# A change to a kernel

A Trainium2 kernel in raw Bass for eight cores. Each change is traced through the code before it is run; then its result is given, and at the end why.

## The inputs

From the reference program:

~~~python
kernel_name = 'mk_prb_d1_jaxref_2048_5a4065'
def setup_inputs(seed: int = 0):
    np.random.seed(seed)
    _w = jnp.asarray
    def _L0_attn_setup():
        import jax, jax.numpy as jnp
        import numpy as np
        NUM_HEADS = 16
        LN_EPS = 1e-05
        def _rope(x):
            S, D = (x.shape[-2], x.shape[-1])
            rot = D // 2
            inv_freq = 1.0 / 10000.0 ** (jnp.arange(0, rot, 2, dtype=jnp.float32) / rot)
            ang = jnp.arange(S, dtype=jnp.float32)[:, None] * inv_freq[None, :]
            ang = jnp.repeat(ang, 2, axis=-1)
            cos, sin = (jnp.cos(ang), jnp.sin(ang))
            xr, xp = (x[..., :rot], x[..., rot:])
            x1, x2 = (xr[..., 0::2], xr[..., 1::2])
            rot_half = jnp.stack((-x2, x1), axis=-1).reshape(xr.shape)
            xr = xr * cos + rot_half * sin
            return jnp.concatenate([xr, xp], axis=-1)
        key = jax.random.key(seed)
        k1, k2, k3 = jax.random.split(key, 3)
        B, S, D = (4, 2048, 2048)
        X = jax.random.normal(k1, (B, S, D), dtype=jnp.float32)
        ln_w = jnp.ones((D,), dtype=jnp.float32)
        ln_b = jnp.zeros((D,), dtype=jnp.float32)
        W_in = jax.random.normal(k2, (D, 3 * D), dtype=jnp.float32) * 0.02
        W_out = jax.random.normal(k3, (D, D), dtype=jnp.float32) * 0.02
        return {'X': X, 'ln_w': ln_w, 'ln_b': ln_b, 'W_in': W_in, 'W_out': W_out}
    _L0_attn_in = _L0_attn_setup()
    def _L0_ffn_setup():
        import jax, jax.numpy as jnp
        import numpy as np
        ZERO_POINT = 128.0
        def _dequant(wq, scale):
            return (wq.astype(jnp.float32) - ZERO_POINT) * scale[:, None]
        key = jax.random.key(seed)
        ks = jax.random.split(key, 7)
        H, I = (2048, 8192)
        B, S = (2, 2048)
        hidden_state = jax.random.normal(ks[0], (B, S, H), dtype=jnp.float32)
        gate_w = jax.random.randint(ks[1], (I, H), 0, 256, dtype=jnp.int32)
        up_w = jax.random.randint(ks[2], (I, H), 0, 256, dtype=jnp.int32)
        down_w = jax.random.randint(ks[3], (H, I), 0, 256, dtype=jnp.int32)
        gate_scale = jax.random.uniform(ks[4], (I,), dtype=jnp.float32) * 0.02
        up_scale = jax.random.uniform(ks[5], (I,), dtype=jnp.float32) * 0.02
        down_scale = jax.random.uniform(ks[6], (H,), dtype=jnp.float32) * 0.02
        return {'hidden_state': hidden_state, 'gate_w': gate_w, 'gate_scale': gate_scale, 'up_w': up_w, 'up_scale': up_scale, 'down_w': down_w, 'down_scale': down_scale}
    _L0_ffn_in = _L0_ffn_setup()
    _d = {
        "L0_attn_X": _L0_attn_in["X"],
        "L0_attn_ln_w": _L0_attn_in["ln_w"],
        "L0_attn_ln_b": _L0_attn_in["ln_b"],
        "L0_attn_W_in": _L0_attn_in["W_in"],
        "L0_attn_W_out": _L0_attn_in["W_out"],
        "L0_ffn_gate_w": _L0_ffn_in["gate_w"],
        "L0_ffn_gate_scale": _L0_ffn_in["gate_scale"],
        "L0_ffn_up_w": _L0_ffn_in["up_w"],
        "L0_ffn_up_scale": _L0_ffn_in["up_scale"],
        "L0_ffn_down_w": _L0_ffn_in["down_w"],
        "L0_ffn_down_scale": _L0_ffn_in["down_scale"],
    }
    _x0 = _d["L0_attn_X"]
    _d["L0_attn_X"] = jax.random.normal(jax.random.fold_in(jax.random.key(seed), 1), (4, 2048, 2048), dtype=_x0.dtype)
    del _x0
    return _d
~~~

## The kernel

This version passes the check below. Parts that the changes do not touch are left out, as marked.

~~~python
import math
from contextlib import ExitStack
import numpy as np
import ml_dtypes
import concourse.bass as bass
import concourse.mybir as mybir
from concourse.bass_utils import run_bass_kernel_spmd
F32 = mybir.dt.float32
BF16 = mybir.dt.bfloat16
AF = mybir.ActivationFunctionType
ALU = mybir.AluOpType
AX = mybir.AxisListType
BF = ml_dtypes.bfloat16
B, S, D, NH, DH, II = 4, 2048, 2048, 16, 128, 8192
ND = D // 128
NT = S // 128
NTO = 8
NI = II // 128
NJ = 64
SCALE = 1.0 / math.sqrt(DH)
EPS = 1e-5
# ... lines 22 to 34 left out
def plan_of(p):
# ... lines 36 to 40 left out
    total, done, steps = sum(w for w, _ in work), 0.0, [[] for _ in range(64)]
# ... lines 42 to 52 left out
for _i, _item in enumerate(_ORDER):
    FILL[2 + _i * 61 // len(_ORDER)].append(_item)
LATE = [8, 9, 10, 11, 0, 12, 1, 2, 13, 3, 4, 14, 5, 6, 15, 7] + list(range(16, 32))
WHOLE = [sum(_t >= 8 for _t in LATE[:_i + 1]) for _i in range(32)]
BEGUN = [_i + 1 - WHOLE[_i] for _i in range(32)]
PRODUCTS = [(1, 4), (3, 0), (0, 3), (4, 2), (2, 1), (5, 5), (6, 6)]
CASTS = [[[] for _ in range(64)] for _ in range(7)]
for _g in range(7):
    for _q in range(8):
        CASTS[_g][1 + 2 * _q].append(("w", 24 * (_g + 1) + 16 + _q))
        if _g < 6:
            CASTS[_g][17 + 2 * _q].append(("w", 24 * (_g + 2) + _q))
            CASTS[_g][41 + 2 * _q].append(("w", 24 * (_g + 2) + 8 + _q))
    for _q in range(10 if _g < 6 else 4):
        CASTS[_g][44 + 2 * _q].append(("o", 10 * _g + _q))
PARTS = [("w", _n) for _n in range(40)] + [_part for _steps in CASTS for _step in _steps for _part in _step]
RING = {_part: _i for _i, _part in enumerate(PARTS)}
# ... lines 70 to 75 left out
LAST = [3, 3, 3, 2]
BY_VECTOR = [(1, 3, 5, 7), (0, 1, 3, 5, 7, 9, 11, 13), (1, 4, 7, 10, 13), (1, 4, 7, 10, 13)]
# ... lines 78 to 84 stand in the diff
BLOCKS = [(2, 3), (0, 1, 3), (0, 2, 3), (0,)]
STEPS = 128
# ... lines 87 to 101 stand in the diff
    DONE += [(_t, 2 * _f + 1, 4 + _t) for _t in range(4)] + [(_t, 2 * _f, _t) for _t in range(4)]
# ... lines 103 to 110 stand in the diff
        d = {}
        def din(name, shape, dtype):
            d[name] = nc.dram_tensor(name, shape, dtype, kind="ExternalInput").ap()
        din("xb", [S, D], F32)
# ... lines 115 to 129 left out
        d["accs"] = nc.dram_tensor("accs", [NTO * 128, D], F32, kind="Internal").ap()
# ... lines 131 to 134 left out
        def at(name, shape, dtype, offset):
            return nc.alloc_sbuf_tensor_at(name, shape, dtype, offset=offset)
# ... lines 137 to 140 left out
        self.rstd = at("rstd_sb", [128, NT], F32, c + 2816)
        self.nmr = at("nmr_sb", [128, NT], F32, c + 2880)
        self.r1p = at("r1p", [128, NT], F32, c + 2944)
# ... lines 144 to 152 left out
        self.sqa = at("sqa", [128, NTO], F32, c + 5120)
        self.ln2 = at("ln2", [128, NTO], F32, c + 5248)
# ... lines 155 to 160 stand in the diff
        self.km = at("km", [128, 1], F32, c + 5664)
        self.biasc = [at(f"biasc{i}", [128, 2], F32, c + 5696 + 32 * i) for i in range(2)]
# ... lines 163 to 184 left out
        self.xt = [at(f"xt{t}", [128, D], F32, o) for t, o in enumerate(xt_at)]
        self.y = [at(f"y{i}", [128, D], BF16, o) for i, o in enumerate((124672, 202496, 218880, 222976))]
        self.ctxf = at("ctxf", [128, NH * 1024], BF16, a)
# ... lines 188 to 193 stand in the diff
        self.hres = [self.hall[0][:, i, :] for i in range(16)]
# ... lines 195 to 202 left out
        self.bc = [at(f"bc{i}", [128, 8, 512], BF16, 169728 + 8192 * k) for i, k in enumerate((0, 6, 2, 3, 4, 5, 1))]
        self.x1u = at("x1u", [128, 8, 512], BF16, 104192)
# ... lines 205 to 216 stand in the diff
        self.pj = b[0:2]
# ... lines 218 to 222 left out
        self.po = b[0:4]
        sem = lambda name: st.enter_context(nc.semaphore(name))
        self.s_const = [sem(f"s_const{i}") for i in range(5)]
        self.s_cs = [sem(f"s_cs{i}") for i in range(4)]
        self.s_vconst = sem("s_vconst")
# ... lines 228 to 246 left out
        self.s_ws = [sem(f"s_ws{i}") for i in range(2)]
# ... lines 248 to 257 left out
        self.s_ms = sem("s_ms")
# ... lines 259 to 269 left out
        self.s_poe = sem("s_poe")
        self.s_po = sem("s_po")
        self.s_pf = sem("s_pf")
        self.s_pp = sem("s_pp")
        self.s_poa = sem("s_poa")
# ... lines 275 to 280 stand in the diff
        self.s_pr = sem("s_pr")
        self.s_m = sem("s_m")
# ... lines 283 to 286 left out
        self.s_h = sem("s_h")
        self.s_hd = [sem(f"s_hd{i}") for i in range(2)]
        self.s_hb = [sem(f"s_hb{i}") for i in range(7)]
        self.s_ds = [sem(f"s_ds{i}") for i in range(2)]
# ... lines 291 to 305 stand in the diff
        self.nv = 0
# ... lines 307 to 309 left out
    def sync(self, e):
        d = self.d
        self.load_x(e, 0)
        for i, (name, dst) in enumerate([("lnwc", self.lnw), ("lnbc", self.lnb), ("idf", self.idf)]):
            e.dma_start(out=dst[:, :], in_=d[name][:, :]).then_inc(self.s_const[i], 16)
# ... lines 315 to 359 left out
        for i, (name, dst) in enumerate([("gscp", self.gsc), ("uscp", self.usc)]):
# ... lines 361 to 402 left out
        e.wait_ge(self.s_po, 16)
        self.load_wob(e, 3)
        for j in range(2, NJ):
# ... lines 406 to 408 left out
        for n in range(8):
            e.wait_ge(self.s_pr, NJ - 1 if n < 4 else NJ)
# ... lines 411 to 413 left out
        e.wait_ge(self.s_m, 7 * NJ)
        for i in range(2):
            self.load_h(e, i)
        e.wait_ge(self.s_h, 64)
# ... lines 418 to 427 stand in the diff
            self.load_raw(e, n)
        for i in range(12):
            e.wait_ge(self.s_st[i], 16 * (4 if 4 <= i < 8 else 2))
    def load_x(self, e, t):
        e.dma_start(out=self.xt[t][:, :], in_=self.d["xb"][t * 128:(t + 1) * 128, :]).then_inc(self.s_ldx[t], 16)
# ... lines 433 to 437 left out
    def load_part(self, e, part):
        i, (kind, n) = RING[part], part
        if i >= 4:
            before = PARTS[i - 4]
            if before[0] == "w":
                e.wait_ge(self.s_wc, before[1] + 1)
            else:
                self.store_part(e, before)
        src = (self.d["wip"][n // 8, :, n % 8 * 512:(n % 8 + 1) * 512] if kind == "w"
               else self.d["wop"][n // 16, :, n % 16 * 512:(n % 16 + 1) * 512])
        e.dma_start(out=self.wf32[i % 4][:, :], in_=src).then_inc(self.s_wl[i % 4], 16)
    def store_part(self, e, part):
        n = part[1]
        e.wait_ge(self.s_woc, n + 1)
        e.dma_start(out=self.d["wobs"][n // 16, :, n % 16 * 512:(n % 16 + 1) * 512], in_=self.wst[n % 2][:, :]
                    ).then_inc(self.s_ws[n % 2], 16)
    def load_turns(self, e, t):
        for name, dst in (("cosp", self.cos), ("sinp", self.sin)):
# ... lines 456 to 477 left out
    def load_wob(self, e, fg):
        for q in range(2):
            e.wait_ge(self.s_ws[q], 16 * 8 * (fg + 1))
        e.dma_start(out=self.wob[fg][:, :], in_=self.d["wobs"][fg, :, :]).then_inc(self.s_wob[fg], 16)
    def load_job(self, e, j):
        if j >= 2:
            e.wait_ge(self.s_pr, j - 1)
        src = self.d["ubp" if j % 2 else "gbp"][j // 2, :, :]
        e.dma_start(out=self.wr[j % 2][:, :], in_=src).then_inc(self.s_lw[j % 2], 16)
    def spill_h(self, e, p):
        if p < 30:
            e.wait_ge(self.s_h, 2 * p + 2)
            e.dma_start(out=self.d["hs"][p - 16, :, :], in_=self.hring[p % 2][:, :]).then_inc(self.s_hd[p % 2], 16)
    def load_h(self, e, i):
        e.dma_start(out=self.hback[i][:, :], in_=self.d["hs"][i, :, :]).then_inc(self.s_hb[i // 2], 16)
    def load_ds(self, e, q):
        e.dma_start(out=self.dsc[q % 2][:, :], in_=self.d["dsp"][q, :, :]).then_inc(self.s_ds[q % 2], 16)
# ... lines 495 to 501 stand in the diff
        self.first_tensor(e)
# ... lines 503 to 506 left out
    def first_tensor(self, e):
        e.wait_ge(self.s_const[2], 16)
        e.wait_ge(self.s_bs, 2)
        for _ in range(40):
# ... lines 511 to 590 left out
    def proj_tensor(self, e, p, i, c):
# ... lines 592 to 608 left out
        if c == ND - 1:
# ... lines 610 to 616 stand in the diff
        elif j >= 2:
# ... lines 618 to 622 left out
    def attn_tensor(self, e):
        for n in range(64 * 8):
# ... lines 625 to 633 left out
            e.matmul(self.psc[n % 2][:, :], self.k2[g % 2][:, hh * 2048 + kb * 128:hh * 2048 + (kb + 1) * 128],
                     self.q2[g % 2][:, hh * 1024 + qg * 512:hh * 1024 + qg * 512 + 512],
                     start=True, stop=True).then_inc(self.s_ms, 1)
# ... lines 637 to 690 left out
    def out_tensor(self, e):
# ... lines 692 to 703 left out
        for i in range(4, 32):
# ... lines 705 to 710 left out
            first = 14 if LATE[i] < 8 else 0
            for h in range(first, NH):
                self.outproj(e, i, h, first)
    def outproj(self, e, i, h, first):
        fg, tb = LATE[i] // NTO, LATE[i] % NTO
        m = e.matmul(self.po[i % 4][:, :], self.ctxf[:, h * 1024 + tb * 128:h * 1024 + (tb + 1) * 128],
                     self.wob[fg][:, h * 512:(h + 1) * 512], start=(h == first), stop=(h == NH - 1))
        if h == NH - 1:
            m.then_inc(self.s_po, 1)
    def gate_tensor(self, e):
        e.wait_ge(self.s_bc, 5)
        for j in range(NJ):
            e.wait_ge(self.s_pr, j + 1)
            for i, (w, b) in enumerate(PRODUCTS):
# ... lines 725 to 727 left out
                elif n < 4:
                    e.wait_ge(self.s_poe, WHOLE[28 + n])
                for c in range(8):
                    m = e.matmul(self.bank[n % 8][:, :], self.wc[j % 2][:, w * 1024 + c * 128:w * 1024 + (c + 1) * 128],
                                 self.bc[b][:, c, :], start=(c == 0), stop=(c == 7))
                m.then_inc(self.s_m, 1)
# ... lines 734 to 738 left out
            e.wait_ge(self.s_c, 6 * j + {1: 4, 3: 3, 4: 6}[i])
# ... lines 740 to 749 stand in the diff
                    e.wait_ge(self.s_hb[q], 32)
            for j, (first, _, rows) in enumerate(GROUPS[g]):
                for t in range(4):
# ... lines 753 to 761 stand in the diff
            if k < 15:
                m.then_inc(self.s_sp, 1)
    def rows_of(self, k, o, size):
        if k < 8:
            return self.hall[0][:, 2 * k:2 * k + 2, o:o + size]
        if k == 8:
            return self.hall[1][:, :, o:o + size]
        return self.hall[2][:, 2 * (k - 9):2 * (k - 9) + 2, o:o + size]
# ... lines 770 to 781 stand in the diff
            e.wait_ge(self.s_ed, 32 * f + 9 + t)
        else:
            e.wait_ge(self.s_ea, 12 * f + 9 + t)
    def left(self, e, i):
        if i % 16 == 15:
            e.wait_ge(self.s_pg, self.products(i // 16 + 1))
        else:
# ... lines 789 to 818 stand in the diff
        self.first_vector(e)
# ... lines 820 to 888 left out
    def turn_vector(self, e, p, r):
# ... lines 890 to 900 left out
        dst, size = (self.q2[p % 2], 1024) if kind[0] == "Q" else (self.k2[p % 2], 2048)
# ... lines 902 to 969 left out
    def scale_vector(self, e, u):
# ... lines 971 to 977 left out
        if g < 7:
            if g >= 2:
                e.wait_ge(self.s_cd[h % 2], 16 * (g - 1))
            dst, o = self.ctx[g % 2], h % 2 * 1024 + qg * 512
        else:
# ... lines 983 to 1003 stand in the diff
        for dst, one, two, op in ((2, x1t, x2u, ALU.add), (3, x1u, x2u, ALU.subtract), (4, x2t, x1t, ALU.subtract),
                                  (5, x1t, x1u, ALU.add), (6, x2t, x2u, ALU.add))[lo:hi]:
            e.tensor_tensor(self.bc[dst][:, :, :], one[:, :, :], two[:, :, :], op).then_inc(self.s_bc, 1)
    def prep_first(self, e, j):
        wr, wc = self.wr[j % 2], self.wc[j % 2]
        e.wait_ge(self.s_lw[j % 2], 16 * (j // 2 + 1))
        if j >= 2:
            e.wait_ge(self.s_m, 7 * (j - 1))
        self.vmark(e.tensor_scalar(wc[:, 0:2048], wr[:, 2048:4096], -128.0, None, ALU.add))
        self.vmark(e.tensor_scalar(wr[:, 0:2048], wr[:, 0:2048], -128.0, None, ALU.add))
        e.wait_ge(self.s_vself, self.nv)
        e.tensor_add(wc[:, 2048:4096], wr[:, 0:2048], wc[:, 0:2048])
    def prep_second(self, e, j):
        wr, wc = self.wr[j % 2], self.wc[j % 2]
        e.tensor_add(wc[:, 4096:5120], wc[:, 0:1024], wc[:, 1024:2048])
        e.tensor_tensor(wc[:, 5120:6144], wr[:, 1024:2048], wc[:, 0:1024], ALU.subtract)
        e.tensor_tensor(wc[:, 6144:7168], wr[:, 0:1024], wc[:, 1024:2048], ALU.subtract).then_inc(self.s_pr, 1)
    def gate_vector(self, e):
        for j in range(NJ):
            p = j // 2
            b, a, x = (self.bank[(7 * j + i) % 8] for i in (1, 3, 4))
            dst = self.su if j % 2 else self.sg[p % 2]
# ... lines 1026 to 1031 left out
            e.wait_ge(self.s_m, 7 * j + 2)
            if p >= 2 - j % 2:
                e.wait_ge(self.s_h, 2 * p if j % 2 else 2 * p - 2)
            e.tensor_add(c2t, b[:, :], self.sd[:, :]).then_inc(self.s_c, 1)
            if j + 1 < NJ:
                self.prep_second(e, j + 1)
            e.wait_ge(self.s_sn, 4 * j + 2)
            e.wait_ge(self.s_m, 7 * j + 4)
# ... lines 1040 to 1042 left out
            e.tensor_tensor(c2u, c2u, b[:, :], ALU.subtract).then_inc(self.s_c, 1)
            e.wait_ge(self.s_m, 7 * j + 5)
            e.tensor_add(c1u, x[:, :], self.scg[:, :]).then_inc(self.s_c, 1)
# ... lines 1046 to 1099 stand in the diff
                e.wait_ge(self.s_pg, base + t + 1)
                self.adds(e, at[4 + t], at[4 + t], b[t])
# ... lines 1102 to 1145 stand in the diff
    def scalar(self, e):
        self.first_scalar(e)
        self.attn_scalar(e)
        self.out_scalar(e)
# ... lines 1150 to 1156 stand in the diff
        e.wait_ge(self.s_const[0], 16)
        e.wait_ge(self.s_const[1], 16)
# ... lines 1159 to 1206 left out
    def scale_scalar(self, e, t):
        e.wait_ge(self.s_mv, ORD[t] + 1)
        self.amark(e.activation(self.lnv[:, t:t + 1], self.mv[:, t:t + 1, 1], AF.Ln, bias=self.eps2_c[:, :],
                                scale=1.0 + EPS))
        e.wait_ge(self.s_aself, self.na)
        e.activation(self.sc[:, t:t + 1], self.lnv[:, t:t + 1], AF.Exp, scale=-0.5).then_inc(self.s_sc, 1)
    def row_scalar(self, e, t, size):
# ... lines 1214 to 1217 left out
        e.activation(self.xt[t][:, 0:size], self.xt[t][:, 0:size], AF.Identity, bias=self.nm[:, t:t + 1],
                     scale=self.sc[:, t:t + 1]).then_inc(self.s_xha, 1)
# ... lines 1220 to 1225 left out
    def chunks_scalar(self, e, k, cs):
        for c in cs:
            n = 16 * k + c
            e.wait_ge(self.s_tr, n + 1)
            e.activation(self.xn2[k][:, c * 512:(c + 1) * 512], self.pst[n % 4][:, :], AF.Identity,
                         bias=self.lnb[:, c:c + 1], scale=self.lnw[:, c:c + 1]).then_inc(self.s_te, 1)
    def made_scalar(self, e, kind, t):
        self.evict_scalar(e, 0, PLACE[0][kind, t])
    def evict_scalar(self, e, p, i):
        kind, t = TILES[p][i]
        n = 28 * p + i
        src = self.pj[n % 2]
# ... lines 1238 to 1250 left out
        else:
            dst, size = (self.q2[p % 2], 1024) if kind[0] == "Q" else (self.k2[p % 2], 2048)
# ... lines 1253 to 1255 left out
            e.activation(dst[0:64, size + t * 512:size + t * 512 + 512], src[64:128, :], AF.Copy).then_inc(self.s_ev, 1)
    def attn_scalar(self, e):
        for n in range(64 * 8):
            g, s, u, kb = n // 64, n % 64, n // 16, n % 16
            hh = s // 32
            e.wait_ge(self.s_ms, n + 1)
# ... lines 1262 to 1267 left out
            e.activation(self.ebig[:, kb * 512:kb * 512 + 512], self.psc[n % 2][:, :], AF.Exp,
                         bias=self.biasc[g % 2][:, hh:hh + 1], scale=SCALE).then_inc(self.s_ex, 1)
# ... lines 1270 to 1273 left out
            else:
                for k, h in FILL[s]:
                    if h == 13:
# ... lines 1277 to 1296 stand in the diff
        e.wait_ge(self.s_ae, 16 * 8)
        for r in range(2):
            e.wait_ge(self.s_const[3 + r], 16)
        for j in range(NJ):
            d, c, f, g = (self.bank[(7 * j + i) % 8] for i in (0, 2, 5, 6))
            if j:
                self.finish_scalar(e, j - 1, 3)
            e.wait_ge(self.s_m, 7 * j + 1)
            if j:
                e.wait_ge(self.s_c, 6 * (j - 1) + 3)
            e.activation(self.sd[:, :], d[:, :], AF.Copy).then_inc(self.s_sn, 1)
            if j:
                self.finish_scalar(e, j - 1, 0)
            e.wait_ge(self.s_m, 7 * j + 3)
            if j:
                e.wait_ge(self.s_ad, 2 * j)
# ... lines 1313 to 1318 stand in the diff
            e.activation(self.sf[:, :], f[:, :], AF.Copy).then_inc(self.s_sn, 1)
            e.wait_ge(self.s_m, 7 * j + 7)
            e.activation(self.scg[:, :], g[:, :], AF.Copy).then_inc(self.s_sn, 1)
        self.finish_scalar(e, NJ - 1, 3)
        self.finish_scalar(e, NJ - 1, 0)
    def finish_scalar(self, e, j, t):
        p, up = j // 2, j % 2
        dst = (self.su if up else self.sg[p % 2])[:, t * 512:(t + 1) * 512]
# ... lines 1327 to 1329 left out
            e.wait_ge(self.s_ad, 2 * j + (2 if t == 0 else 1))
# ... lines 1331 to 1372 stand in the diff
        e.dma_start(out=self.d["out"][tb * 128:(tb + 1) * 128, q * 512:(q + 1) * 512], in_=self.sums[slot][:, :]
                    ).then_inc(self.s_st[slot], 16)
    def gpsimd(self, e):
# ... lines 1376 to 1419 left out
        for j in range(NJ):
            p = j // 2
            dst = self.su if j % 2 else self.sg[p % 2]
# ... lines 1423 to 1429 left out
            if j % 2 == 0:
                continue
# ... lines 1432 to 1434 left out
            for half in (1, 0):
                e.wait_ge(self.s_f, 4 * j + (3 if half else 4))
# ... lines 1437 to 1451 stand in the diff
    def cast_part(self, e, part):
        i, (kind, n) = RING[part], part
        e.wait_ge(self.s_wl[i % 4], 16 * (i // 4 + 1))
        if kind == "o":
            if n >= 2:
                e.wait_ge(self.s_ws[n % 2], 16 * (n // 2))
# ... lines 1458 to 1463 left out
    def row_pool(self, e, t, first):
        e.wait_ge(self.s_sc, ORD[t] + 1)
        e.wait_ge(self.s_ng, ORD[t] + 1)
        e.tensor_scalar(self.xt[t][:, first:], self.xt[t][:, first:], self.ngm[:, t:t + 1], self.sc[:, t:t + 1],
                        ALU.add, ALU.mult).then_inc(self.s_xhp, 1)
# ... lines 1469 to 1518 left out
        for w, base in enumerate((0, 2048, 4096)):
# ... lines 1520 to 1524 left out
    for fg in range(4):
# ... lines 1526 to 1573 left out
~~~

## The check

Each version is built for the chip and then run in the instruction-level simulator with its race detector on. The run must end, and the outputs must be finite and agree with the reference within bounds. A version can fail by a data race, a semaphore race, a deadlock, NaN or inf, wrong values, a read of memory that it has not written, or a refusal by the build. The simulator fills memory that was never written with NaN and refuses most reads of bytes that still belong to an earlier tile. The race detector takes semaphore waits and drains, with what follows from them, as order. Queue order serves between TensorE's matmuls and transposes, except in the row-tile case below; on another engine it does not order a compute instruction's write after an earlier compute instruction's read, whatever the distance. It also counts as data races, when nothing orders them, two engines on one PSUM bank and 32-partition quadrant, reads included; two matmuls from different row tiles of one tiling mode into one bank and quadrant; and two Pool instructions in which different Q7 cores both read or both write the same 16 partitions, the cores being counted from each operand's start partition. A wait on an engine's compute instruction covers its earlier compute instructions. Most reads of SBUF or PSUM bytes last written under another tensor's name are refused, padding included.

## Change 1, to the kernel above

~~~diff
--- before.py
+++ after.py
@@ -78,7 +78,7 @@
 BY_REST = [tuple(_c for _c in range(16) if _c not in _cs) for _cs in BY_VECTOR]
 OUT = [(_n % 16 in BY_VECTOR[_n // 16], sum((_i % 16 in BY_VECTOR[_i // 16]) == (_n % 16 in BY_VECTOR[_n // 16])
                                             for _i in range(_n + 1))) for _n in range(64)]
-GROUPS = [[(0, (2, 3), (1024, 1536, "-")), (4, (3,), (0, 1024, "+"))],
+GROUPS = [[(0, (3,), (0, 1024, "+")), (4, (2, 3), (1024, 1536, "-"))],
           [(0, (1, 3), (0,)), (4, (0, 1), (0, 512, "-"))],
           [(4, (2, 0), (1536,)), (0, (0, 3), (0, 1536, "+"))],
           [(4, (0,), (512, 1536, "+"))]]
@@ -87,15 +87,12 @@
 PAIRS = list(range(16)) + [30, 31] + list(range(16, 30))
 RAW = [(_i, _b) for _i in range(STEPS) for _b in BLOCKS[_i // 16 % 4]]
 RAWS = {_x: _n for _n, _x in enumerate(RAW)}
-MADE = []
+SUMS, BY_DVE, BY_ACT = [], [], []
 for _i in range(STEPS):
-    _g, _row = _i // 16 % 4, []
-    for _j, _x in enumerate(GROUPS[_g]):
-        if len(_x[2]) == 3:
-            _by_vector = _i < 2 or (_g == 0 and _j == 1) or (_g == 3 and _i % 2 == 0)
-            _row.append((_j, "v" if _by_vector else "p"))
-    MADE.append(_row)
-COUNT = {_e: [sum(_x[1] == _e for _row in MADE[:_i + 1] for _x in _row) for _i in range(STEPS)] for _e in "vp"}
+    _group = GROUPS[_i // 16 % 4]
+    SUMS.append((SUMS[-1] if _i else 0) + sum(len(_x[2]) == 3 for _x in _group))
+    BY_DVE.append((BY_DVE[-1] if _i else 0) + any(len(_x[1]) == 2 for _x in _group))
+    BY_ACT.append((BY_ACT[-1] if _i else 0) + any(len(_x[1]) == 1 for _x in _group))
 DONE = []
 DONE_STEP = []
 for _f in range(2):
@@ -103,8 +100,8 @@
     for _t in range(4):
         DONE += [(4 + _t, 2 * _f, 4 + _t), (4 + _t, 2 * _f + 1, 8 + _t)]
     DONE_STEP += [64 * _f + _k for _k in (36, 39, 42, 45)]
-    DONE_STEP += ([64 + _k for _k in (3, 4, 5, 6, 7, 7, 8, 8, 9, 9, 10, 10)] if _f == 0 else
-                  [64 + _k for _k in (53, 55, 57, 59)] + [128] * 8)
+    DONE_STEP += [64 + _k for _k in ((-12, -10, -8, -6, 4, 5, 6, 8, 9, 10, 12, 13) if _f == 0 else
+                                     (52, 53, 54, 55, 56, 57, 58, 59, 60, 61, 62, 63))]
 class Program:
     def __init__(self, nc, st):
         self.nc = nc
@@ -155,6 +152,7 @@
         self.ngm = at("ngm", [128, NT], F32, c + 5312)
         self.eps2_c = at("eps2_c", [128, 1], F32, c + 5376)
         self.sc = at("sc", [128, NT], F32, c + 5440)
+        self.zero_point = at("zero_point", [128, 1], F32, c + 5408)
         self.nm = at("nm", [128, NT], F32, c + 5504)
         self.mx = at("mx", [128, 6], F32, c + 5568)
         self.qm = at("qm", [128, 1], F32, c + 5632)
@@ -188,6 +186,7 @@
         self.early = [at(f"early{i}", [128, 512], F32, a + 32768 + 2048 * i) for i in range(8)]
         wob_at = [145152, a + 49152, 87808, 145152]
         self.wob = [at(f"wob{i}", [128, 8192], BF16, o) for i, o in enumerate(wob_at)]
+        self.xr = [at(f"xr{i}", [128, 512], F32, o) for i, o in enumerate((112384, 114432, 227072))]
         self.xst = [at(f"xst{i}", [128, 512], F32, (161536, 136960)[i // 4] + 2048 * (i % 4)) for i in range(8)]
         self.hall = [at("hall0", [128, 16, 2048], BF16, a), at("hall1", [128, 2, 2048], BF16, 161536),
                      at("hall2", [128, 14, 2048], BF16, 169728)]
@@ -205,12 +204,13 @@
         self.x2t = at("x2t", [128, 8, 512], BF16, 128768)
         self.hback = [self.hall[2][:, i, :] for i in range(14)]
         self.raw = [at(f"raw{i}", [128, 1024], BF16, 116480 + 2048 * i) for i in range(8)]
-        self.wd = [[at(f"wd{i}{j}", [128, 1024], BF16, 87808 + 4096 * i + 2048 * j) for j in range(2)] for i in range(2)]
+        self.wd = [[at(f"wd{i}{j}", [128, 1024], BF16, o + 2048 * j) for j in range(2)]
+                   for i, o in enumerate((87808, 91904, 102144))]
         self.hd = [[at(f"hd{i}{j}", [128, 2, 512], BF16, o) for j, o in enumerate(os)]
-                   for i, os in enumerate(((96000, 98048), (100096, 157440)))]
-        self.xl = [at(f"xl{i}", [128, 512], F32, 102144 + 2048 * i) for i in range(3)]
-        self.accl = [at(f"accl{i}", [128, 512], F32, 108288 + 2048 * i) for i in range(3)]
-        self.dsc = [at(f"dsc{i}", [128, 512], F32, o) for i, o in enumerate((114432, 159488))]
+                   for i, os in enumerate(((96000, 98048), (100096, 157440), (106240, 108288)))]
+        self.xl = [at(f"xl{i}", [128, 512], F32, 110336 + 2048 * i) for i in range(3)]
+        self.dsc = [at(f"dsc{i}", [128, 512], F32, o) for i, o in enumerate((227072, 159488))]
+        self.tail = [at(f"tail{i}", [128, 512], F32, o) for i, o in enumerate((89856, 98048))]
         self.sums = [at(f"sums{i}", [128, 512], F32, 132864 + 2048 * i) for i in range(12)]
         self.bank = [nc.alloc_psum_tensor(f"bank{i}", [128, 512], F32) for i in range(8)]
         b = self.bank
@@ -275,6 +275,9 @@
         self.s_r1p = sem("s_r1p")
         self.s_as = [sem(f"s_as{i}") for i in range(8)]
         self.s_ae = sem("s_ae")
+        self.s_xr = [sem(f"s_xr{i}") for i in range(3)]
+        self.s_xn = sem("s_xn")
+        self.s_pob = sem("s_pob")
         self.s_xl = sem("s_xl")
         self.s_bc = sem("s_bc")
         self.s_lw = [sem(f"s_lw{i}") for i in range(2)]
@@ -291,15 +294,14 @@
         self.s_lr = [sem(f"s_lr{i}") for i in range(8)]
         self.s_wd = sem("s_wd")
         self.s_hv = sem("s_hv")
-        self.s_hp = sem("s_hp")
+        self.s_wa = sem("s_wa")
+        self.s_pm = sem("s_pm")
+        self.s_pu = sem("s_pu")
         self.s_sp = sem("s_sp")
         self.s_pg = sem("s_pg")
         self.s_ed = sem("s_ed")
         self.s_ea = sem("s_ea")
         self.s_lx = [sem(f"s_lx{i}") for i in range(3)]
-        self.s_la = [sem(f"s_la{i}") for i in range(3)]
-        self.s_rx = sem("s_rx")
-        self.s_ra = sem("s_ra")
         self.s_fm = sem("s_fm")
         self.s_fn = sem("s_fn")
         self.s_st = [sem(f"s_st{i}") for i in range(12)]
@@ -418,10 +420,10 @@
         for q in range(2):
             self.load_ds(e, q)
         for n in range(8, len(RAW)):
-            if n % 2 == 0 and n // 2 - 3 < 7:
-                for i in (2 * (n // 2 - 3), 2 * (n // 2 - 3) + 1):
+            if n < 14:
+                for i in (2 * (n - 7), 2 * (n - 7) + 1):
                     self.load_h(e, i)
-            if RAW[n] == (75, 2):
+            if RAW[n] == (84, 0):
                 e.wait_ge(self.s_fn, 16)
                 for q in (2, 3):
                     self.load_ds(e, q)
@@ -495,7 +497,9 @@
     def load_raw(self, e, n):
         i, b = RAW[n]
         if n >= 8:
-            e.wait_ge(self.s_wd, RAW[n - 8][0] + 1)
+            before = RAW[n - 8][0]
+            e.wait_ge(self.s_wd, BY_DVE[before])
+            e.wait_ge(self.s_wa, BY_ACT[before])
         e.dma_start(out=self.raw[n % 8][:, :], in_=self.d["dwp"][64 * (i // 64) + 16 * b + i % 16, :, :]
                     ).then_inc(self.s_lr[n % 8], 16)
     def tensor(self, e):
@@ -610,7 +614,7 @@
             m.then_inc(self.s_pj, 1)
     def norm_tensor(self, e, p, j):
         if p == 0 and j == 0:
-            e.wait_ge(self.s_vconst, 5)
+            e.wait_ge(self.s_vconst, 6)
         e.wait_ge(self.s_jn, 6 * p + j + 1)
         if p:
             e.wait_ge(self.s_nr, 6 * p + j)
@@ -740,10 +744,9 @@
     def down_tensor(self, e):
         for i in range(STEPS):
             f, g, k = i // 64, i // 16 % 4, i % 16
-            e.wait_ge(self.s_wd, i + 1)
-            e.wait_ge(self.s_hv, COUNT["v"][i])
-            if COUNT["p"][i]:
-                e.wait_ge(self.s_hp, COUNT["p"][i])
+            e.wait_ge(self.s_wa, BY_ACT[i])
+            e.wait_ge(self.s_wd, BY_DVE[i])
+            e.wait_ge(self.s_hv, SUMS[i])
             if i == 16:
                 e.wait_ge(self.s_h, 64)
                 for q in range(7):
@@ -753,9 +756,9 @@
                     if k == 0:
                         self.free_tensor(e, f, g, j, t)
                     for o in range(2):
-                        src = (self.hd[i % 2][j][:, o, t * 128:(t + 1) * 128] if len(rows) == 3
+                        src = (self.hd[i % 3][j][:, o, t * 128:(t + 1) * 128] if len(rows) == 3
                                else self.rows_of(k, rows[0] + t * 128, 128)[:, o, :])
-                        m = e.matmul(self.bank[first + t][:, :], src, self.wd[i % 2][j][:, o * 512:(o + 1) * 512],
+                        m = e.matmul(self.bank[first + t][:, :], src, self.wd[i % 3][j][:, o * 512:(o + 1) * 512],
                                      start=(k == 0 and o == 0), stop=(k == 15 and o == 1))
                     if k == 15:
                         m.then_inc(self.s_pg, 1)
@@ -770,12 +773,14 @@
     def free_tensor(self, e, f, g, j, t):
         if g == 0 and f == 0:
             self.taken_tensor(e, 7 * NJ - 8 + (t if j == 0 else 4 + t))
+        elif g == 0 and j == 0:
+            e.wait_ge(self.s_ed, 18 + 2 * t)
         elif g == 0:
-            e.wait_ge(self.s_ed, 18 + 2 * t if j == 0 else 26 + 2 * t)
+            e.wait_ge(self.s_ed, 26 + 2 * t)
         elif g == 1 and j == 0:
+            e.wait_ge(self.s_ea, 12 * f + t + 1)
+        elif g == 1:
             e.wait_ge(self.s_ed, 32 * f + t + 1)
-        elif g == 1:
-            e.wait_ge(self.s_ea, 12 * f + t + 1)
         elif g == 2 and j == 0:
             e.wait_ge(self.s_ea, 12 * f + 5 + t)
         elif g == 2:
@@ -789,30 +794,21 @@
             e.wait_ge(self.s_sp, i + 1 - i // 16)
     def products(self, n):
         return 28 * (n // 4) + 8 * (n % 4)
-    def sum_rows(self, e, i, engine):
-        k = i % 16
-        for j, by in MADE[i]:
-            if by != engine:
-                continue
-            if i < 2:
-                e.wait_ge(self.s_m, 7 * (NJ - 1))
-            else:
-                self.left(e, i - 2)
-            if i < 16 and k == 8:
-                e.wait_ge(self.s_h, 64)
-            if i < 16 and k > 8:
-                e.wait_ge(self.s_hb[k - 9], 32)
-            one, two, op = GROUPS[i // 16 % 4][j][2]
-            e.tensor_tensor(self.hd[i % 2][j][:, :, :], self.rows_of(k, one, 512), self.rows_of(k, two, 512),
-                            ALU.add if op == "+" else ALU.subtract).then_inc(self.s_hv if engine == "v" else self.s_hp, 1)
+    def room(self, e, i):
+        if i < 2:
+            e.wait_ge(self.s_m, 7 * (NJ - 1))
+        elif i == 2:
+            e.wait_ge(self.s_m, 7 * NJ)
+        else:
+            self.left(e, i - 3)
     def vmark(self, inst):
         inst.then_inc(self.s_vself, 1)
         self.nv += 1
     def vector(self, e):
         for dst, val in ((self.halves, 0.0), (self.ones_f, 1.0), (self.eps_c, EPS),
-                         (self.eps2_c, EPS * EPS)):
+                         (self.eps2_c, EPS * EPS), (self.zero_point, -128.0)):
             e.memset(dst[:, :], val).then_inc(self.s_vconst, 1)
-        e.wait_ge(self.s_vconst, 4)
+        e.wait_ge(self.s_vconst, 5)
         for h in (0, 64):
             m = e.memset(self.halves[h:h + 64, h:h + 64], 1.0)
         m.then_inc(self.s_vconst, 1)
@@ -983,21 +979,31 @@
             dst, o = self.ctxf, h * 1024 + qg * 512
         e.tensor_mul(dst[:, o:o + 512], self.pcx[u % 2][:, :], self.rb[:, :]).then_inc(self.s_cx, 1)
     def out_vector(self, e):
+        self.vmark(e.tensor_scalar(self.r1p[:, 0:NTO], self.rstd[:, 0:NTO], 1.0, None, ALU.add))
+        e.tensor_mul(self.nmr[:, 0:NTO], self.ngm[:, 0:NTO], self.rstd[:, 0:NTO]).then_inc(self.s_r1p, 1)
         self.rows_of_products(e, 0, 2)
         done = 2
-        for i in range(16):
+        for i in range(32):
             k = LATE[i]
+            e.wait_ge(self.s_po, i + 1)
             if k < 8:
-                e.wait_ge(self.s_po, i + 1)
                 e.tensor_add(self.early[k][:, :], self.po[i % 4][:, :], self.early[k][:, :]).then_inc(self.s_poa, 1)
-                if k in (0, 2, 4):
-                    self.rows_of_products(e, done, done + 1)
-                    done += 1
-        e.tensor_scalar(self.r1p[:, 0:NTO], self.rstd[:, 0:NTO], 1.0, None, ALU.add)
-        e.tensor_mul(self.nmr[:, 0:NTO], self.ngm[:, 0:NTO], self.rstd[:, 0:NTO]).then_inc(self.s_r1p, 1)
-        e.wait_ge(self.s_po, 24)
-        self.prep_first(e, 0)
-        self.prep_second(e, 0)
+                e.wait_ge(self.s_xn, i + 1)
+                e.wait_ge(self.s_poa, BEGUN[i])
+                e.tensor_add(self.early[k][:, :], self.early[k][:, :], self.xr[i % 3][:, :]).then_inc(self.s_pob, 1)
+            else:
+                n = WHOLE[i] - 1
+                if n >= 8:
+                    e.wait_ge(self.s_as[n % 8], 16 * (n // 8))
+                e.wait_ge(self.s_xn, i + 1)
+                e.tensor_add(self.xst[n % 8][:, :], self.po[i % 4][:, :], self.xr[i % 3][:, :]).then_inc(self.s_poe, 1)
+            if k in (0, 2, 4):
+                self.rows_of_products(e, done, done + 1)
+                done += 1
+            if i == 25:
+                self.prep_first(e, 0)
+            if i == 27:
+                self.prep_second(e, 0)
     def rows_of_products(self, e, lo, hi):
         e.wait_ge(self.s_xl, 64)
         x1t, x2u, x1u, x2t = self.bc[0], self.bc[1], self.x1u, self.x2t
@@ -1046,54 +1052,57 @@
             e.wait_ge(self.s_c, 6 * j + 3)
             e.tensor_tensor(c1t, c1t, x[:, :], ALU.subtract).then_inc(self.s_c, 1)
     def weights_vector(self, e, i):
-        if i < 2:
-            e.wait_ge(self.s_m, 7 * (NJ - 1))
-        else:
-            self.left(e, i - 2)
-        group = GROUPS[i // 16 % 4]
+        k, group = i % 16, GROUPS[i // 16 % 4]
+        self.room(e, i)
         for j, (_, parts, _) in enumerate(group):
-            for b in parts:
-                n = RAWS[i, b]
-                e.wait_ge(self.s_lr[n % 8], 16 * (n // 8 + 1))
-            raw, dst = [self.raw[RAWS[i, b] % 8] for b in parts], self.wd[i % 2][j]
-            if len(parts) == 1:
-                m = e.tensor_scalar(dst[:, :], raw[0][:, :], -128.0, None, ALU.add)
-            else:
-                m = e.tensor_tensor(dst[:, :], raw[0][:, :], raw[1][:, :], ALU.subtract)
-        m.then_inc(self.s_wd, 1)
-        self.sum_rows(e, i, "v")
+            if len(parts) == 2:
+                for b in parts:
+                    n = RAWS[i, b]
+                    e.wait_ge(self.s_lr[n % 8], 16 * (n // 8 + 1))
+                one, two = (self.raw[RAWS[i, b] % 8] for b in parts)
+                m = e.tensor_tensor(self.wd[i % 3][j][:, :], one[:, :], two[:, :], ALU.subtract)
+        if i // 16 % 4 < 3:
+            m.then_inc(self.s_wd, 1)
+        if i < 16 and k == 8:
+            e.wait_ge(self.s_h, 64)
+        if i < 16 and k > 8:
+            e.wait_ge(self.s_hb[k - 9], 32)
+        for j, (_, _, rows) in enumerate(group):
+            if len(rows) == 3:
+                one, two, op = rows
+                e.tensor_tensor(self.hd[i % 3][j][:, :, :], self.rows_of(k, one, 512), self.rows_of(k, two, 512),
+                                ALU.add if op == "+" else ALU.subtract).then_inc(self.s_hv, 1)
     def down_vector(self, e):
-        e.wait_ge(self.s_h, 64)
         n = 0
-        for i in range(1, STEPS + 1):
-            g = i // 16 - 1
-            if i % 16 == 1 and i > 16:
-                self.add_first(e, g)
-            if i < STEPS:
-                self.weights_vector(e, i)
-            if i % 16 == 1 and i > 16:
-                self.add_rest(e, g)
-            while n < 32 and DONE_STEP[n] == i < STEPS:
-                self.finish_vector(e, n)
+        for i in range(1, STEPS):
+            border = i % 16 == 2 and i > 16
+            if border:
+                self.add_first(e, i // 16 - 1)
+            self.weights_vector(e, i)
+            if border:
+                self.add_rest(e, i // 16 - 1)
+            while n < 32 and DONE_STEP[n] == i:
+                if n < 24:
+                    self.finish_vector(e, n)
+                else:
+                    self.before_vector(e, n)
                 n += 1
-        self.add_first(e, 7)
-        while n < 32:
-            if n == 28:
-                self.add_rest(e, 7)
-            self.finish_vector(e, n)
-            n += 1
+        for n in range(24, 32):
+            self.last_vector(e, n)
     def adds(self, e, dst, one, two, op=ALU.add):
         e.tensor_tensor(dst[:, :], one[:, :], two[:, :], op).then_inc(self.s_ed, 1)
     def add_first(self, e, n):
         f, g = n // 4, n % 4
         at, b, base = self.sums, self.bank, self.products(n)
+        if n == 0:
+            e.wait_ge(self.s_h, 64)
         if g == 0:
             for t in range(4):
                 if f:
                     e.wait_ge(self.s_st[t], 16)
                 e.wait_ge(self.s_ea, 12 * f + t + 1)
-                e.wait_ge(self.s_pg, base + t + 1)
-                self.adds(e, at[t], at[4 + t], b[t])
+                e.wait_ge(self.s_pg, base + 4 + t + 1)
+                self.adds(e, at[t], at[4 + t], b[4 + t])
         elif g == 1:
             for t in range(4):
                 e.wait_ge(self.s_ea, 12 * f + t + 1)
@@ -1102,44 +1111,67 @@
             for t in range(4):
                 e.wait_ge(self.s_ea, 12 * f + 5 + t)
                 self.adds(e, at[8 + t], at[8 + t], b[t])
-        elif g == 2:
+        elif g == 3:
+            for t in range(4):
+                e.wait_ge(self.s_pg, base + t + 1)
+                e.wait_ge(self.s_ed, 32 * f + 13 + t)
+                self.adds(e, at[4 + t], at[4 + t], b[4 + t])
+                e.wait_ge(self.s_ed, 32 * f + 18 + 2 * t)
+                self.adds(e, at[8 + t], at[8 + t], b[4 + t])
+    def add_rest(self, e, n):
+        f, g = n // 4, n % 4
+        at, b, base = self.sums, self.bank, self.products(n)
+        if g == 2:
             for t in range(4):
                 e.wait_ge(self.s_ed, 32 * f + t + 1)
                 e.wait_ge(self.s_ea, 12 * f + 9 + t)
                 self.adds(e, at[t], at[t], at[4 + t])
-        else:
-            for t in range(2):
-                self.add_last(e, f, t, base)
-    def add_rest(self, e, n):
-        f, g = n // 4, n % 4
-        at, b, base = self.sums, self.bank, self.products(n)
-        if g == 2:
             for t in range(4):
                 e.wait_ge(self.s_pg, base + 4 + t + 1)
                 e.wait_ge(self.s_ed, 32 * f + 13 + t)
                 self.adds(e, at[t], at[t], b[t])
                 e.wait_ge(self.s_ed, 32 * f + 9 + t)
                 self.adds(e, at[8 + t], at[8 + t], b[t], ALU.subtract)
-        elif g == 3:
-            for t in range(2, 4):
-                self.add_last(e, f, t, base)
-    def add_last(self, e, f, t, base):
-        at, b = self.sums, self.bank
-        e.wait_ge(self.s_pg, base + t + 1)
-        e.wait_ge(self.s_ea, 12 * f + 9 + t)
-        self.adds(e, at[4 + t], at[4 + t], b[4 + t])
-        e.wait_ge(self.s_ed, 32 * f + 18 + 2 * t)
-        self.adds(e, at[8 + t], at[8 + t], b[4 + t])
+    def summed(self, e, n):
+        f, o, slot = n // 16, n % 16, DONE[n][2]
+        t = slot % 4
+        if o < 4:
+            e.wait_ge(self.s_ed, 32 * f + 5 + t)
+        elif o < 8:
+            e.wait_ge(self.s_ed, 32 * f + 17 + 2 * t)
+        elif f == 0:
+            e.wait_ge(self.s_ed, 25 + 2 * t if slot < 8 else 26 + 2 * t)
+        else:
+            e.wait_ge(self.s_ed, 32 + (13 + t if slot < 8 else 18 + 2 * t))
     def finish_vector(self, e, n):
         _, q, slot = DONE[n]
-        f, o, t = n // 16, n % 16, slot % 4
         dst = self.sums[slot]
-        e.wait_ge(self.s_ds[q % 2], 16 * (f + 1))
-        e.wait_ge(self.s_ed, 32 * f + (5 + t if o < 4 else 17 + 2 * t if o < 8 else 25 + 2 * t if slot < 8 else 26 + 2 * t))
+        e.wait_ge(self.s_ds[q % 2], 16 * (n // 16 + 1))
+        self.summed(e, n)
         e.tensor_mul(dst[:, :], dst[:, :], self.dsc[q % 2][:, :]).then_inc(self.s_fm, 1)
-        e.wait_ge(self.s_ra, n + 1)
+        e.wait_ge(self.s_lx[n % 3], 16 * (n // 3 + 1))
         e.wait_ge(self.s_fm, n + 1)
         e.tensor_add(dst[:, :], dst[:, :], self.xl[n % 3][:, :]).then_inc(self.s_fn, 1)
+    def before_vector(self, e, n):
+        _, q, slot = DONE[n]
+        dst = self.sums[slot]
+        e.wait_ge(self.s_ds[q % 2], 16 * 2)
+        self.summed(e, n)
+        e.tensor_mul(dst[:, :], dst[:, :], self.dsc[q % 2][:, :]).then_inc(self.s_pm, 1)
+        e.wait_ge(self.s_lx[n % 3], 16 * (n // 3 + 1))
+        e.wait_ge(self.s_pm, n - 23)
+        e.tensor_add(dst[:, :], dst[:, :], self.xl[n % 3][:, :]).then_inc(self.s_pu, 1)
+    def last_vector(self, e, n):
+        _, q, slot = DONE[n]
+        dst = self.sums[slot]
+        tmp = self.tail[n % 2]
+        e.wait_ge(self.s_pg, self.products(7) + slot % 4 + 1)
+        if n >= 26:
+            e.wait_ge(self.s_fn, n - 1)
+        e.tensor_mul(tmp[:, :], self.bank[4 + slot % 4][:, :], self.dsc[q % 2][:, :]).then_inc(self.s_fm, 1)
+        e.wait_ge(self.s_pu, n - 23)
+        e.wait_ge(self.s_fm, n + 1)
+        e.tensor_add(dst[:, :], dst[:, :], tmp[:, :]).then_inc(self.s_fn, 1)
     def amark(self, inst):
         inst.then_inc(self.s_aself, 1)
         self.na += 1
@@ -1150,7 +1182,7 @@
         self.gate_scalar(e)
         self.down_scalar(e)
     def first_scalar(self, e):
-        e.wait_ge(self.s_vconst, 4)
+        e.wait_ge(self.s_vconst, 5)
         for t in range(4):
             self.scale_scalar(e, t)
             self.row_scalar(e, t, 2048 if t < 3 else 1024)
@@ -1277,20 +1309,37 @@
                         e.wait_ge(self.s_pf, k + 1)
                         e.activation(self.early[k][:, :], self.po[k % 2][:, :], AF.Copy).then_inc(self.s_pp, 1)
     def out_scalar(self, e):
+        e.wait_ge(self.s_r1p, 1)
+        e.wait_ge(self.s_ms, 512)
+        for q in range(2):
+            e.wait_ge(self.s_ws[q], 16 * 32)
+        for i in range(3):
+            self.load_xr(e, i)
+        for i in range(2):
+            self.xr_scalar(e, i)
         for i in range(32):
             t, fg = LATE[i] % NTO, LATE[i] // NTO
             dst = self.d["accs"][t * 128:(t + 1) * 128, fg * 512:(fg + 1) * 512]
+            if i + 2 < 32:
+                self.xr_scalar(e, i + 2)
             if fg == 0:
-                e.wait_ge(self.s_poa, BEGUN[i])
+                e.wait_ge(self.s_pob, BEGUN[i])
                 e.dma_start(out=dst, in_=self.early[t][:, :]).then_inc(self.s_ae, 16)
             else:
                 n = WHOLE[i] - 1
-                e.wait_ge(self.s_po, i + 1)
-                if n >= 8:
-                    e.wait_ge(self.s_as[n % 8], 16 * (n // 8))
-                e.activation(self.xst[n % 8][:, :], self.po[i % 4][:, :], AF.Copy).then_inc(self.s_poe, 1)
                 e.wait_ge(self.s_poe, n + 1)
                 e.dma_start(out=dst, in_=self.xst[n % 8][:, :]).then_inc(self.s_as[n % 8], 16)
+            if i + 3 < 32:
+                self.load_xr(e, i + 3)
+    def load_xr(self, e, i):
+        t, fg = LATE[i] % NTO, LATE[i] // NTO
+        e.dma_start(out=self.xr[i % 3][:, :], in_=self.d["xb"][t * 128:(t + 1) * 128, fg * 512:(fg + 1) * 512]
+                    ).then_inc(self.s_xr[i % 3], 16)
+    def xr_scalar(self, e, i):
+        t = LATE[i] % NTO
+        e.wait_ge(self.s_xr[i % 3], 16 * (i // 3 + 1))
+        e.activation(self.xr[i % 3][:, :], self.xr[i % 3][:, :], AF.Identity, bias=self.nmr[:, t:t + 1],
+                     scale=self.r1p[:, t:t + 1]).then_inc(self.s_xn, 1)
     def gate_scalar(self, e):
         for r in range(8):
             e.wait_ge(self.s_as[r], 16 * 3)
@@ -1313,6 +1362,9 @@
             e.activation(self.scg[:, :], c[:, :], AF.Copy).then_inc(self.s_sn, 1)
             self.finish_scalar(e, j, 2)
             self.finish_scalar(e, j, 1)
+            if j == NJ - 1:
+                self.weights_scalar(e, 0)
+                self.weights_scalar(e, 1)
             e.wait_ge(self.s_m, 7 * j + 6)
             if j:
                 e.wait_ge(self.s_ad, 2 * j - 1)
@@ -1331,42 +1383,48 @@
         scale = (self.usc if up else self.gsc)[:, 2 * p + t // 2:2 * p + t // 2 + 1]
         e.activation(dst, dst, AF.Identity if up else AF.Silu, scale=scale).then_inc(self.s_f, 1)
     def down_scalar(self, e):
-        e.wait_ge(self.s_h, 64)
         e.wait_ge(self.s_m, 7 * NJ)
-        e.wait_ge(self.s_r1p, 1)
         for n in range(3):
             self.load_rest(e, n)
-        for n in range(2):
-            self.rest_scalar(e, n)
-        for n in range(32):
-            f, o = n // 16, n % 16
-            if o == 0:
-                self.copy_scalar(e, f, 0)
-                self.copy_scalar(e, f, 1)
-            if o == 4:
-                self.copy_scalar(e, f, 2)
+        n = 0
+        for i in range(2, STEPS):
+            if i % 16 == 2 and i > 16:
+                self.copy_scalar(e, i // 64, i // 16 % 4 - 1)
+            self.weights_scalar(e, i)
+            while n < 29 and DONE_STEP[n] + 2 - n // 24 <= i:
+                if n < 24:
+                    self.store_out(e, n)
+                self.load_rest(e, n + 3)
+                n += 1
+        for n in range(24, 32):
             self.store_out(e, n)
-            if n + 3 < 32:
-                self.load_rest(e, n + 3)
-            if n + 2 < 32:
-                self.rest_scalar(e, n + 2)
+    def weights_scalar(self, e, i):
+        for j, (_, parts, _) in enumerate(GROUPS[i // 16 % 4]):
+            if len(parts) == 1:
+                n = RAWS[i, parts[0]]
+                self.room(e, i)
+                e.wait_ge(self.s_lr[n % 8], 16 * (n // 8 + 1))
+                e.activation(self.wd[i % 3][j][:, :], self.raw[n % 8][:, :], AF.Identity, bias=self.zero_point[:, :]
+                             ).then_inc(self.s_wa, 1)
     def copy_scalar(self, e, f, g):
+        if g not in (0, 1, 2):
+            return
+        if f == 0 and g == 0:
+            e.wait_ge(self.s_h, 64)
         for t in range(4):
             slot, before = (4 + t, 2 * f) if g == 0 else (8 + t, f) if g == 1 else (4 + t, 2 * f + 1)
             if before:
                 e.wait_ge(self.s_st[slot], 16 * before)
-            e.wait_ge(self.s_pg, self.products(4 * f + g) + (0 if g == 2 else 4) + t + 1)
-            e.activation(self.sums[slot][:, :], self.bank[4 + t][:, :], AF.Copy).then_inc(self.s_ea, 1)
-    def rest_scalar(self, e, n):
-        tb = DONE[n][0]
-        e.wait_ge(self.s_lx[n % 3], 16 * (n // 3 + 1))
-        e.activation(self.xl[n % 3][:, :], self.xl[n % 3][:, :], AF.Identity, bias=self.nmr[:, tb:tb + 1],
-                     scale=self.r1p[:, tb:tb + 1]).then_inc(self.s_rx, 1)
+            e.wait_ge(self.s_pg, self.products(4 * f + g) + (4 if g == 1 else 0) + t + 1)
+            e.activation(self.sums[slot][:, :], self.bank[(0 if g == 0 else 4) + t][:, :], AF.Copy).then_inc(self.s_ea, 1)
     def load_rest(self, e, n):
         tb, q, _ = DONE[n]
-        for name, dst, sem in (("xb", self.xl, self.s_lx), ("accs", self.accl, self.s_la)):
-            e.dma_start(out=dst[n % 3][:, :], in_=self.d[name][tb * 128:(tb + 1) * 128, q * 512:(q + 1) * 512]
-                        ).then_inc(sem[n % 3], 16)
+        if n >= 27:
+            e.wait_ge(self.s_pu, n - 26)
+        elif n >= 3:
+            e.wait_ge(self.s_fn, n - 2)
+        e.dma_start(out=self.xl[n % 3][:, :], in_=self.d["accs"][tb * 128:(tb + 1) * 128, q * 512:(q + 1) * 512]
+                    ).then_inc(self.s_lx[n % 3], 16)
     def store_out(self, e, n):
         tb, q, slot = DONE[n]
         e.wait_ge(self.s_fn, n + 1)
@@ -1437,15 +1495,6 @@
                 o = half * 1024
                 e.tensor_mul(h[:, o:o + 1024], self.sg[p % 2][:, o:o + 1024], self.su[:, o:o + 1024]
                              ).then_inc(self.s_h, 1)
-        n = 0
-        for i in range(STEPS + 1):
-            if i < STEPS:
-                self.sum_rows(e, i, "p")
-            while n < 32 and (DONE_STEP[n] <= i + 3 and n < 26 or i == STEPS):
-                e.wait_ge(self.s_rx, n + 1)
-                e.wait_ge(self.s_la[n % 3], 16 * (n // 3 + 1))
-                e.tensor_add(self.xl[n % 3][:, :], self.xl[n % 3][:, :], self.accl[n % 3][:, :]).then_inc(self.s_ra, 1)
-                n += 1
     def cast_pool(self, e, j):
         for q in range(8):
             self.cast_part(e, ("w", 8 * j + q))
~~~

### Trace

1. The hunks in order.
   - `GROUPS[0]` swaps which product uses banks 0-3 and which uses banks 4-7.
   - `MADE/COUNT` become `SUMS`, `BY_DVE` and `BY_ACT`. `DONE_STEP` is changed.
   - New constant `zero_point` at c+5408; new `xr` at 112384, 114432 and 227072.
   - `wd` and `hd` go from two slots to three. `xl`, `dsc[0]` and `tail` get new addresses; `accl` goes.
   - Semaphores: `s_xr`, `s_xn`, `s_pob`, `s_wa`, `s_pm`, `s_pu` in; `s_hp`, `s_la`, `s_rx`, `s_ra` out.
   - `load_h` and `load_ds` are retimed; `load_raw` waits on two counts.
   - `down_tensor`, `free_tensor` and `room` follow.
   - `out_vector`/`out_scalar` add the residual early.
   - `weights_vector` is split with `weights_scalar`. The adds, finishes and stores are rearranged, and Pool's down loop is removed.

2. Constants. Five memsets plus halves give `s_vconst` 6, and `norm_tensor` waits 6. The queue waits 5 before halves. ScalarE waits 5, which covers `zero_point`, the fifth memset. eps2_c ends at c+5380 and sc starts at c+5440, so c+5408 is free of both. Closed.

3. Down counts. Are the per-step increments what the waits expect? For g=0..2 DVE adds one `s_wd` per step; for g=3 none, and `m` is not touched. ScalarE adds one `s_wa` for g=0 `(3,)` and for g=3 `(0,)`. `s_hv` takes 2,1,1,1 per step over g=0..3, as `SUMS` does. `load_raw` waits on both counts of the former user, so block 3 of g=0, read by both engines, is covered.

4. Three slots. `room(i)` for i≥3 waits `left(i-3)`, the last PE reader of slot i%3. For i=47's successor 50, `left(47)` is `s_pg >= products(3)` = 24, all of step 47. wd[2] 102144-106240, hd[2] 106240-110336 and xl 110336-116480 follow one another. `prep` writes 7168 columns, 14336 bytes, so the odd `wc` fits 102144-116480, consistent with `room(2)` waiting 7·64 while slots 0 and 1 wait 7·63.

5. Banks and sums. Group 0 first product is now copied from bank t at `s_pg` t+1; DVE adds bank 4+t at 5+t. `s_ed` runs 1-4 (g0), 5-12 (g1), 13-24 (g2), 25-32 (g3). PE for g=1 j=0 waits the copy (`s_ea` 12f+t+1), j=1 waits `s_ed` 32f+t+1. For f=1, g=0, the waits 18+2t and 26+2t are the last reads of those banks. Closed by count.

6. Could the border at i=18 deadlock? `add_first(0)` needs PE step 15 only; PE step 16 then waits for that add and the ScalarE copy, itself at i=18. At i=50 the copy into slot 4+t waits `s_st[4+t] >= 16`; those stores are issued at ScalarE steps 38, 41, 44 and 47. At i=82 it waits 32; items 8, 10, 12 and 14 are stored by step 78. At i=114 it waits 48; items 16-19 are stored by 111. No cycle.

7. Residual loads. Item 11 at DVE 72 needs `load_rest(11)`, issued at ScalarE 70 after item 8 (DVE 68). Item 23 at DVE 119 needs the load at ScalarE 118. Item 26 at 122 is loaded at 121; item 27 at 123 is loaded at 121 after `s_pu` 1. Item 31 waits `s_pu` 5, which is item 28, the former user of xl[1]. `load_ds` at raw (84,0) waits `s_fn` 16, met at DVE step 77. Closed.

8. The tail. `add_first(7)` is never called, since i stops at 127; `last_vector` supplies bank 4+t instead. `before_vector` scales slot 4+t after `s_ed` 32+13+t, which has read it, and slot 8+t after 32+18+2t. `scale·sum + residual + scale·bank` equals the old expression. tail[0] overlays wd[0][1], tail[1] hd[0][1]; g=3 uses neither [1] slot and `s_pg` 53+ covers PE. Reuse waits `s_fn >= n-1`, item n-2.

9. Output stage. `xr_scalar` computes x·(1+rstd)+nmr after `s_r1p` and the load. DVE waits `s_po` and `s_xn`; `load_xr(i+3)` follows a wait on `s_pob` or `s_poe` of item i, so the slot is free. Each xst is reused after `s_as`. The early tile's second add waits `s_poa`. `accs` then holds attention plus residual, which is what `load_rest` reads. PSUM is read by VectorE with one PSUM operand, legal by the Trainium skill's PSUM page.

10. `prep_first(0)` at i=25 overwrites bytes of wob[2] (87808-104192). Items 16-23 use fg=2 and `s_po` 26 has been met. Closed. `prep_second(1)` reaches 112384-116480, over xr[0] and xr[1], read last by items 30 and 31. Does DVE wait? `s_m` 2 alone covers only `s_poe` 22. But the add from `sd` before it needs ScalarE's copy, and `gate_scalar` follows the wait for the last `s_poe`, 24, and `s_as`. The `s_sn` wait for that add lies in left-out lines, though its operand requires it.

11. 227072+2048 = 229120, under 229376, the 224 KiB that the Trainium skill's SBUF page gives as active. xr[2] and dsc[0] share it; `load_ds` waits `s_h` 64, long after.

12. The removed `e.wait_ge(self.s_h, 64)` at the head of `down_vector`. Rows for k<8 lie in hall0, covered by the gate stage's wait `s_h >= 2p` = 62. For k=8 the wait is present, for k>8 `s_hb`. The sums get `s_h` 64 in `add_first(0)` and `copy_scalar(0,0)`. One place remains: hd[1][1] at 157440, written at i=1 with only `s_m` 441. Is that a gate temporary? If `sd`, its DVE reads end at `s_c` 6j+3, and DVE waits exactly that before its last gate subtraction. If `sf` or `scg`, ScalarE and Pool may still use it, a race. The declarations of these three are left out, so no fault is shown.

13. `weights_scalar(0)` and `(1)` inside job 63 wait `s_m` 441 and raws 1 and 3, loaded after `s_pr` 63. Neither depends on later ScalarE work of job 63. The even `wc`, which wd[0] and wd[1] overlay, is done at 441.

14. Forecast: the counts, slots and orders agree throughout. The riskiest access is hd[1][1] at step 1, closed by the `s_c` 6j+3 wait if `sd` lies there. A data race there is the main alternative. A pass is expected.

Verdict before the run: it passes the check (chance of passing: 70 in 100).

### Result

The version passed the check. It also gave the right result on a Trainium2 chip.

## Why change 1 passed

A near version deadlocked:

~~~text
DeadlockException: Deadlock detected!
simulate(): machine quiescent with 5 timeline(s) still parked — deadlock:
  Core 0: ACT waits for PE, PE waits for DVE, DVE waits for ACT.
  Core 0: ACT is stuck at I-24368 (EventSemaphore, just before kernel.py:1408): s_sp (Sem233) is 117 and must be >= 118. PE I-15568 (Matmult, kernel.py:761) would add 1, but comes 8 instructions after I-15560, where PE is stuck; 2 more instructions would add to it.
[cut]
~~~

From that version to this one:

~~~diff
--- before.py
+++ after.py
@@ -1392,10 +1392,9 @@
                 self.copy_scalar(e, i // 64, i // 16 % 4 - 1)
             self.weights_scalar(e, i)
-            while n < 24 and DONE_STEP[n] + 2 <= i:
-                self.store_out(e, n)
+            while n < 29 and DONE_STEP[n] + 2 - n // 24 <= i:
+                if n < 24:
+                    self.store_out(e, n)
                 self.load_rest(e, n + 3)
                 n += 1
-        for n in range(27, 32):
-            self.load_rest(e, n)
         for n in range(24, 32):
             self.store_out(e, n)
~~~

The riskiest point is the last residual loads, which ScalarE must issue while DVE is still in its step loop. `before_vector` runs for items 24-31 at DVE steps 120-127, and item 27, at step 123, waits `s_lx[0]` for 160.

The near version loaded only up to item 26 inside ScalarE's loop; loads 27-31 stood after it. Its message fits. ScalarE waits `s_sp` 118, which is `room(127)` calling `left(124)`. PE has posted 117, through step 123. I-15568 comes 8 instructions after I-15560, which fits the eight matmuls of step 124. PE is there likely held by `s_hv`, since DVE sits in item 27 before `weights_vector(124)`. The load DVE needs lies behind ScalarE's loop, which closes the cycle.

In the passing version `while n < 29 and DONE_STEP[n] + 2 - n // 24 <= i:` issues load 27 at ScalarE step 121, after `s_pu` 1 from item 24 at DVE step 120. Load 31 comes at step 125, after `s_pu` 5 from item 28 at DVE step 124, and serves step 127. At step 125 ScalarE needs of PE only step 122 finished. DVE step 124 needs of PE only step 121, and of ScalarE's loads load 28, issued at ScalarE step 122, so neither closes a loop. The rule, that a queue stops at an unmet wait, rests on the code and the message.

The trace in hindsight. Step 7 decided the real risk: it put load 27 at ScalarE step 121 ahead of its use at DVE step 123, and tied load 31 to `s_pu` 5. It did not follow what ScalarE and PE need at those steps; counted above, that closes too. Step 14 named hd[1][1] instead as the riskiest access. Steps 12 and 14 left it open because the declarations of `sd`, `sf` and `scg` are left out; the pass shows that the checker found no race there, without saying which of the three, if any, lies at 157440. Step 10 also leaned on a left-out `s_sn` wait, and step 4's place for the odd `wc` on a left-out declaration.

To carry over. When work moves into a step loop on one engine, check that every load it waits for is issued before or inside the other engine's loop, at a point that engine can reach without the waiting engine's later steps; run the last few items by number.
